# A change to a kernel

A Trainium2 kernel in raw Bass. Each change is traced through the code before it is run; then its result is given, and at the end why.

## The inputs

From the reference program:

~~~python
kernel_name = 'mk_macaron_d1_jaxref_r4_18c11b'
_drawn_inputs = setup_inputs
def setup_inputs(seed: int=0):
    np.random.seed(seed)
    _w = jnp.asarray
    def _L0_attn_setup():
        import jax, jax.numpy as jnp
        import numpy as np
        import math
        E, N, K, R = (256, 16, 4, 64)
        B, L = (2, 512)
        key = jax.random.key(seed)
        ks = jax.random.split(key, 8)
        gn = lambda k, sh, sc: jax.random.normal(k, sh, dtype=jnp.float32) * sc
        W_z = gn(ks[0], (E, E), E ** (-0.5))
        W_params = gn(ks[1], (R + 2 * N, E), E ** (-0.5))
        conv_w = gn(ks[2], (E, 1, K), 0.5)
        dt_std = R ** (-0.5) * 0.1
        W_dt = jax.random.uniform(ks[3], (E, R), jnp.float32, -dt_std, dt_std)
        b_dt = jnp.full((E,), math.log(math.expm1(0.001)), dtype=jnp.float32)
        A_log = jnp.tile(jnp.log(jnp.arange(1, N + 1, dtype=jnp.float32))[None, :], (E, 1))
        D = jnp.ones((E,), dtype=jnp.float32)
        W_out = gn(ks[4], (E, E), E ** (-0.5))
        x = jax.random.normal(ks[5], (B, L, E), dtype=jnp.float32)
        return dict(x=x, W_z=W_z, W_params=W_params, conv_w=conv_w, W_dt=W_dt, b_dt=b_dt, A_log=A_log, D=D, W_out=W_out)
    _L0_attn_in = _L0_attn_setup()
    def _L0_ffn_setup():
        import jax, jax.numpy as jnp
        import numpy as np
        DIM = 256
        HIDDEN = 768
        SCALE = 1.0 / 127.0
        def _dequant(w_int, dtype):
            return w_int.astype(dtype) * jnp.asarray(SCALE, dtype)
        key = jax.random.key(seed)
        k_x, k_g, k_u, k_d = jax.random.split(key, 4)
        x = jax.random.normal(k_x, (4, 512, DIM), dtype=jnp.float32)
        w_gate = jax.random.randint(k_g, (HIDDEN, DIM), -127, 128, dtype=jnp.int32)
        w_up = jax.random.randint(k_u, (HIDDEN, DIM), -127, 128, dtype=jnp.int32)
        w_down = jax.random.randint(k_d, (DIM, HIDDEN), -127, 128, dtype=jnp.int32)
        return {'x': x, 'w_gate': w_gate, 'w_up': w_up, 'w_down': w_down}
    _L0_ffn_in = _L0_ffn_setup()
    _d = {'L0_attn_x': _L0_attn_in['x'], 'L0_attn_W_z': _L0_attn_in['W_z'], 'L0_attn_W_params': _L0_attn_in['W_params'], 'L0_attn_conv_w': _L0_attn_in['conv_w'], 'L0_attn_W_dt': _L0_attn_in['W_dt'], 'L0_attn_b_dt': _L0_attn_in['b_dt'], 'L0_attn_A_log': _L0_attn_in['A_log'], 'L0_attn_D': _L0_attn_in['D'], 'L0_attn_W_out': _L0_attn_in['W_out'], 'L0_ffn_w_gate': _L0_ffn_in['w_gate'], 'L0_ffn_w_up': _L0_ffn_in['w_up'], 'L0_ffn_w_down': _L0_ffn_in['w_down']}
    _x0 = _d['L0_attn_x']
    _d['L0_attn_x'] = jax.random.normal(jax.random.fold_in(jax.random.key(seed), 1), (16, 1024, 256), dtype=_x0.dtype)
    del _x0
    return _d
def setup_inputs(seed=0):
    import zlib
    import numpy as np
    out = dict(_drawn_inputs(seed))
    spreads = {'L0_attn_b_dt': (-6.907255172729492, 0.6), 'L0_attn_D': (1.0, 0.6)}
    factors = {'L0_attn_W_z': 8.0,
     'L0_attn_W_params': 8.0,
     'L0_attn_conv_w': 8.0,
     'L0_attn_W_dt': 8.0,
     'L0_attn_A_log': 8.0,
     'L0_attn_W_out': 8.0}
    for name, (base, spread) in spreads.items():
        noise = np.random.default_rng([zlib.crc32(name.encode()), seed]).standard_normal(out[name].shape)
        drawn = base * np.exp(spread * noise) if base else spread * noise
        out[name] = jnp.asarray(drawn.astype(out[name].dtype))
    for name, factor in factors.items():
        out[name] = (out[name] * factor).astype(out[name].dtype)
    return out
~~~

## The kernel

This version passes the check below. Parts that the changes do not touch are left out, as marked.

~~~python
from contextlib import ExitStack
import numpy as np
import concourse.bass as bass
from concourse import mybir
ALU = mybir.AluOpType
ACT = mybir.ActivationFunctionType
AX_X = mybir.AxisListType.X
F32 = mybir.dt.float32
F32R = mybir.dt.float32r
F16 = mybir.dt.float16
I32 = mybir.dt.int32
P = 128
B, L, E = 16, 1024, 256
HID = 768
N, KW, R = 16, 4, 64
EH = E // P
CH = 512
NC = L // CH
TJ = CH // P
HM = HID // P
AHEAD, DECAYS = 2, 4
TERMS = 2
HIDS = 3
TANHS = 4
BANKS = 6
EPS = 1e-5
A_MIN = 1e-5
XS = 1024.0
Q = 127.0
GATE_HALF = 0.5 / (XS * Q)
H_SCALE = 0.25 / (XS * Q) ** 2
OUT_SCALE = 1.0 / Q
C_ROW, CD_ROW = 64, 96
PROWS = CD_ROW + N
LOOP_FROM, LOOP_TO = 2, 14
AT = {
    "gate": [0.87], "op": [3.88, 3.99, 4.08, 4.42], "ra": [3.44, 4.99, 5.66, 6.46], "dn1": [8.69, 8.72, 15.44, 15.85],
    "rs1": [8.8, 8.9, 16.04, 16.05], "dn2": [22.12, 22.8, 29.25, 31.79], "rs2": [22.88, 23.43, 32.25, 33.28],
    "ln3": [5.25, 9.94], "lr3": [5.75, 9.69], "lx3": [8.74, 12.06], "T3": [9.26, 14.82], "Te3": [9.38, 14.95],
    "Ts3": [11.21, 14.82], "Tl3": [11.26, 15.37], "ln2": [9.7, 16.14], "lr2": [9.64, 15.45], "lx2": [11.19, 17.3],
    "T2": [11.62, 17.93], "Te2": [14.99, 18.7], "ln1": [20.5, 27.62], "lr1": [20.62, 29.25], "lx1": [23.62, 32],
    "T1": [30, 33.76], "Te1": [28.38, 33.37], "Ts1": [30.2, 36.33], "Tl1": [29.38, 42.76], "pm": [18.57, 19.3],
    "pe": [19.2, 19.49], "pl": [20.37], "cv": [19.75, 21.88, 25.25, 26.62], "thcv": [20.44, 22.13, 25.18, 26.25],
    "us": [21.74, 22.69, 26.36, 27.07], "u0": [28.38], "dt": [20.75, 20.12, 24.07, 25.57], "da": [21.5, 20.5, 25.2, 26.07],
    "dl": [22.62, 22.88, 27.57, 27.57], "dp": [22.68, 23.62, 27.64, 28.95], "dt0": [31.18],
    "rm": [26.38, 27.89, 28.38, 30.38], "ai": [29.38, 28.45, 29.75, 34.84], "z": [4.56, 5.69, 4.56, 6.44],
    "thz": [5.68, 5.06, 4.31, 5.68], "zs": [6.56, 6.8, 5.56, 6.68], "gu1": [-2, 7], "gu2": [14, 21], "st": [30, 33.37],
    "ld": [12.51, 14.25], "d": [36.49, 38.99],
    "bc": [-0.1, 0.9, 1.15, 0.9, 1.15, 0.9, 0.9, 0.9, 1.02, 0.9, 0.9, 0.9, 1.52, 0.9, 0.9, 0.9], "cm": [1.4], "ex": [0.02],
}
PACE = {"gu1": 0.9, "gu2": 0.95}
LAGS = {"th": 0.23, "sh": 0.93, "hi": 1.94, "lo": 2.21}
def steps(b):
    ssm, ffn1, ffn2, ln1 = 0 <= b < B, 0 <= b + 1 < B, 0 <= b - 1 < B, 1 <= b + 2 < B
    out = []
    def put(name, i, *ev):
        out.append((AT[name][i], len(out), ev))
    def rows(f, bt):
        for c in range(NC):
            for kind in ("ln", "lr", "lx", "T", "Te") + (("Ts", "Tl") if f != 2 else ()):
                put(f"{kind}{f}", c, kind, f, bt, c)
    def hidden(f, bt):
        for c in range(NC):
            for m in range(HM):
                q = AT[f"gu{f}"][c] + m * PACE[f"gu{f}"]
                for lag, ev in ((0, ("gu",)), (LAGS["th"], ("th", "gu")), (LAGS["sh"], ("sh",)), (LAGS["hi"], ("hi",)),
                                (LAGS["lo"], ("lo",))):
                    out.append((q + lag, len(out), ev + (f, bt, c, m)))
    def down(f, bt):
        for c in range(NC):
            for jp in range(2):
                put(f"dn{f}", 2 * c + jp, "dn", f, bt, c, jp)
                put(f"rs{f}", 2 * c + jp, "rs", f, bt, c, jp)
    if ssm:
        for q in range(2 * N):
            out.append((q, -1, ("scan", b, q // EH, q % EH)))
            out.append((q + AT["cm"][0], len(out), ("cm", b, q // EH, q % EH)))
        for s in range(N):
            out.append((EH * s + AT["bc"][s], len(out), ("bc", b, s)))
        for h in range(EH):
            for c in range(NC):
                put("z", EH * h + c, "z", b, h, c)
                put("thz", EH * h + c, "th", "z", b, h, c)
                put("zs", EH * h + c, "zs", b, h, c)
    for q in range(2 * N):
        row, slot = (b, q + AHEAD) if q + AHEAD < 2 * N else (b + 1, q + AHEAD - 2 * N)
        if 0 <= row < B:
            out.append((q + AT["ex"][0], len(out), ("ex", row, slot // EH, slot % EH)))
    if ffn2:
        put("gate", 0, "gate", b - 1)
        for jp in range(2 * NC):
            put("op", jp, "op", b - 1, jp)
            put("ra", jp, "ra", b - 1, jp)
        rows(3, b - 1)
        hidden(2, b - 1)
        down(2, b - 1)
        for c in range(NC):
            put("st", c, "st", b - 1, c)
    if ffn1:
        hidden(1, b + 1)
        down(1, b + 1)
        rows(2, b + 1)
        for c in range(NC):
            put("pm", c, "pm", b + 1, c)
            put("pe", c, "pe", b + 1, c)
        put("pl", 0, "pl", b + 1)
        for h in range(EH):
            for c in range(NC):
                i = EH * h + c
                put("cv", i, "cv", b + 1, h, c)
                put("thcv", i, "th", "cv", b + 1, h, c)
                put("us", i, "us", b + 1, h, c)
                for kind in ("dt", "da", "dl", "dp", "rm", "ai"):
                    put(kind, i, kind, b + 1, h, c)
            put("d", h, "d", b + 1, h)
        put("u0", 0, "u0", b + 1)
        put("dt0", 0, "dt0", b + 1)
    if ln1:
        for c in range(NC):
            put("ld", c, "ld", b + 2, c)
# ... lines 121 to 126 left out
class Counts:
    def __init__(self):
        self.at, self.bank, self.prev, self.total, self.was = {}, {}, {}, {}, {}
        last = {}
        self.slope = {}
        count, jobs, order = {}, 0, {}
        for b in range(-1, B + 1):
            for ev in steps(b):
                kind = ev[0]
                if kind == "T" and ev[1] != 2:
                    self.was[ev] = last.get(("gu", ev[3]))
                elif kind == "hi":
                    self.was[ev] = last.get("dn")
                elif kind == "lx":
                    self.was[ev] = last.get("T")
                if kind in ("lx", "T"):
                    assert last.get("row", "T") != kind, "rows are normalised and transposed in turns"
                    last["row"] = kind
                if kind == "gu":
                    last["gu", ev[3]] = ev + ("up",)
                elif kind == "dn":
                    last["dn"] = ev
                elif kind == "T":
                    last["T"] = ev + (EH - 1,)
                for job in self.jobs(ev):
                    k = jobs % BANKS
                    self.bank[job] = k
                    self.at["ready", job] = self.at["free", job] = (k, jobs // BANKS + 1)
# ... lines 155 to 163 left out
        one, two = self.total[LOOP_FROM - 1], self.total[LOOP_FROM + 1]
# ... lines 165 to 168 left out
    def jobs(ev):
        kind = ev[0]
        if kind == "gu":
            return [ev + ("gate",), ev + ("up",)]
        if kind == "T":
            return [ev + (h,) for h in range(EH)]
        return [ev] if kind in ("dn", "op", "z", "pm", "cv", "dt", "rm") else []
    @staticmethod
    def increments(ev):
        kind = ev[0]
# ... lines 179 to 182 left out
        if kind == "cm":
            return [("weighted", 1), ("summed", 1)]
        one = {"bc": "c_spread", "gate": "gated", "pe": "c_high", "u0": "u_first", "dt0": "dt_first", "ai": "acc_begun",
               "d": "du", "da": "sp_exp", "dl": "sp_ln", "dp": "sp_sum", "th": "tanh", "hi": "hi",
               "lo": "lo", "lr": "rstd", "Ts": "lowered", "lx": "normed", "ex": "decay", "scan": "scanned"}
        if kind in one:
            return [(one[kind], {"gate": EH, "da": 2, "dp": 3, "dl": 3, "lr": 4, "Ts": EH}.get(kind, 1))]
        if kind in ("ld", "st"):
            return [(f"{kind}{ev[2]}", 16)]
        return []
def macaron_kernel(nc, x, W_z, W_params, conv_w, W_dt, b_dt, A_log, D, W_out, w_gate, w_up, w_down, out):
    K = Counts()
    with ExitStack() as ctx:
        def sb(name, shape, dt=F32):
            return ctx.enter_context(nc.sbuf_tensor(name, shape, dt))
        def sem(name):
            return ctx.enter_context(nc.semaphore(name))
# ... lines 200 to 212 left out
        hid_hi = sb("hid_hi", [P, HM, CH], F16)
        hid_lo = sb("hid_lo", [P, HM, CH], F16)
        zs = sb("zs", [P, EH, L])
# ... lines 216 to 219 left out
        c_parts = [sb(f"c_parts{i}", [P, L], F32R) for i in range(2)]
        ring = sb("ring", [P, DECAYS + 2 + TERMS, L])
        decay, g, cg = ring[:, 0:DECAYS, :], ring[:, DECAYS:DECAYS + 2, :], ring[:, DECAYS + 2:DECAYS + 2 + TERMS, :]
        acc = [sb(f"acc{i}", [P, EH, L]) for i in range(2)]
# ... lines 224 to 257 left out
        work = [ctx.enter_context(nc.psum_tensor(f"work{i}", [P, CH], F32)) for i in range(BANKS)]
        c_bank = ctx.enter_context(nc.psum_tensor("c_bank", [P, L], F32))
        ready = [sem(f"bank_ready{i}") for i in range(BANKS)]
        free = [sem(f"bank_free{i}") for i in range(BANKS)]
        S = {s: sem(s) for s in K.slope}
        w_landed, w_set, w_turned, w_kept = sem("w_landed"), sem("w_set"), sem("w_turned"), sem("w_kept")
        s_ident, s_exp, s_set, s_flag, s_fix = sem("s_ident"), sem("s_exp"), sem("s_set"), sem("s_flag"), sem("s_fix")
        def wait(eng, what, step, turn, less=0, apart=False):
            if (what, step) not in K.at:
                return
            s, n = K.at[what, step]
            n -= less
            if what in ("ready", "free"):
                s, slope = (ready if what == "ready" else free)[s], K.bank_slope
            else:
                s, slope = S[s], K.slope[s]
            if turn is not None:
                n = eng.to_reg(turn * slope + n) if apart else turn * slope + n
                if apart:
                    eng.wait_ge(s_set, 1)
            eng.wait_ge(s, n)
        def wait_before(eng, what, step, back, turn):
            before = K.prev[what, step]
            if len(before) >= back:
                wait(eng, what, before[-back], turn)
        def bank(job):
            return work[K.bank[job]]
        def done(job):
            return ready[K.bank[job]]
        def freed(job):
            return free[K.bank[job]]
        def parts(eng, part):
            for b in range(-1, LOOP_FROM):
                part(b, None)
            with eng.Fori(0, (LOOP_TO - LOOP_FROM) // 2) as turn:
                for b in (LOOP_FROM, LOOP_FROM + 1):
                    part(b, turn)
            for b in range(LOOP_TO, B + 1):
                part(b, None)
        def row(b, turn):
            return b if turn is None else turn * 2 + b
# ... lines 299 to 317 left out
            def part(b, turn):
                for ev in steps(b):
                    if ev[0] == "ld":
                        _, bt, c = ev
                        wait(sp, "free", ("dn", 1, bt - 1, c, 1), turn)
                        src = x[row(bt, turn)].rearrange("(c j p) e -> c p j e", c=NC, p=P)[c]
                        sp.dma_start(x_in[:, c * TJ:(c + 1) * TJ, :], src).then_inc(S[f"ld{c}"], 16)
                    elif ev[0] == "st":
                        _, bt, c = ev
                        wait(sp, "free", ("dn", 2, bt, c, 1), turn)
                        dst = out[row(bt, turn)].rearrange("(c j p) e -> c p j e", c=NC, p=P)[c]
                        sp.dma_start(dst, x_fin[:, c * TJ:(c + 1) * TJ, :]).then_inc(S[f"st{c}"], 16)
# ... lines 330 to 333 left out
        def _(pe):
# ... lines 335 to 337 left out
            def turn_group(blocks):
                nonlocal n
                if n >= BANKS:
                    pe.wait_ge(w_kept, n - BANKS + 1)
                for i, src in enumerate(blocks):
                    k, m = src.shape
                    last = pe.transpose(work[n % BANKS][0:m, i * P:i * P + k], src, ident[0:k, 0:k])
                last.then_inc(w_turned, 1)
                n += 1
# ... lines 347 to 362 left out
            def part(b, turn):
                def take(job):
                    s, n = K.at["free", job]
                    if n > 1:
                        n -= 1
                        pe.wait_ge(free[s], n if turn is None else turn * K.bank_slope + n)
                    return bank(job)
                for ev in steps(b):
# ... lines 371 to 390 left out
                    elif kind == "gu":
                        _, f, bt, c, m = ev
                        wait(pe, "free", ("T", 1 if f == 1 else 3, bt, c, EH - 1), turn)
                        for w, name in ((wg_t, "gate"), (wu_t, "up")):
                            job = ev + (name,)
# ... lines 396 to 401 left out
                    elif kind == "dn":
                        _, f, bt, c, jp = ev
                        wait(pe, "lo", ("lo", f, bt, c, HM - 1), turn)
                        dst = take(ev)
                        for j in range(2):
                            t = (2 * jp + j) * P
                            for m in range(HM):
                                for i, part_ in enumerate((hid_hi, hid_lo)):
                                    last = pe.matmul(dst[:, j * E:(j + 1) * E], part_[:, m, t:t + P], wd_t[:, m, :],
                                                     start=(m == 0 and i == 0), stop=(m == HM - 1 and i == 1))
                        last.then_inc(done(ev), 1)
                    elif kind == "op":
                        _, bt, jp = ev
                        wait(pe, "gated", ("gate", bt), turn)
                        dst = take(ev)
                        for j in range(2):
                            t = (2 * jp + j) * P
                            for h in range(EH):
                                last = pe.matmul(dst[:, j * E:(j + 1) * E], acc[bt % 2][:, h, t:t + P], wo_t[:, h, :],
                                                 start=(h == 0), stop=(h == EH - 1))
# ... lines 422 to 430 left out
                    elif kind == "pm":
                        _, bt, c = ev
                        wait(pe, "free", ("T", 2, bt, c, EH - 2), turn)
                        wait(pe, "free", ("T", 2, bt, c, EH - 1), turn)
                        dst = take(ev)
                        for k in range(EH):
# ... lines 437 to 447 left out
                    elif kind == "dt":
                        _, bt, h, c = ev
                        wait(pe, "c_high", ("pe", bt, c), turn)
                        dst = take(ev)
                        pe.matmul(dst[:], wdt_t[:, h * P:(h + 1) * P], params[0:R + 1, c * CH:(c + 1) * CH],
                                  start=True, stop=True).then_inc(done(ev), 1)
                    elif kind == "rm":
                        _, bt, h, c = ev
                        wait(pe, "c_high", ("pe", bt, c), turn)
                        dst = take(ev)
                        pe.matmul(dst[:], inv_a_t[CD_ROW:CD_ROW + N, h * P:(h + 1) * P],
                                  params[CD_ROW:CD_ROW + N, c * CH:(c + 1) * CH],
                                  start=True, stop=True).then_inc(done(ev), 1)
                    elif kind == "bc":
                        _, bt, s = ev
                        wait(pe, "free", ("pm", bt, NC - 1), turn)
                        if s:
                            wait(pe, "weighted", ("cm", bt, s - 1, EH - 1), turn)
                        else:
                            wait(pe, "weighted", ("cm", bt - 1, N - 1, EH - 1), turn)
                        for c in range(NC):
                            last = pe.matmul(c_bank[:, c * CH:(c + 1) * CH], pick[C_ROW:P, s:s + 1].to_broadcast([P - C_ROW, P]),
                                             c_parts[bt % 2][C_ROW:P, c * CH:(c + 1) * CH], start=True, stop=True)
                        last.then_inc(S["c_spread"], 1)
            parts(pe, part)
        @block.scalar
        def _(act):
            act.wait_ge(w_landed, 16 * 11)
            nc.scalar.activation(a_coef[:], a_coef[:], ACT.Exp).then_inc(s_exp, 1)
            act.wait_ge(w_kept, groups)
            act.wait_ge(s_set, 1)
            def part(b, turn):
                for ev in steps(b):
                    kind = ev[0]
                    if kind == "lx":
                        _, f, bt, c = ev
                        slot = K.at["normed", ev][1] % 2
                        src = {1: x_in, 2: x_mid[bt % 2], 3: x_fin}[f]
                        wait(act, "ready", K.was[ev], turn)
                        wait(act, "rstd", ("lr",) + ev[1:], turn)
                        for j in range(TJ):
# ... lines 489 to 511 left out
                    elif kind == "th":
                        job = ev[1:] + (("gate",) if ev[1] == "gu" else ())
                        wait(act, "ready", job, turn)
                        before = K.prev["tanh", ev]
                        if len(before) == TANHS:
                            was = before[0][1:]
                            wait(act, "free", was + ("gate",) if was[0] == "gu" else was, turn)
                        slot = K.at["tanh", ev][1] % TANHS
                        nc.scalar.activation(tanh[:, slot, :], bank(job)[:], ACT.Tanh,
                                             scale=GATE_HALF if ev[1] == "gu" else 0.5).then_inc(S["tanh"], 1)
                    elif kind == "hi":
                        _, f, bt, c, m = ev
                        wait(act, "free", ("gu",) + ev[1:] + ("up",), turn)
                        if m == 0:
                            wait(act, "ready", K.was[ev], turn)
                        slot = K.at["hi", ev][1] % HIDS
                        nc.scalar.activation(hid_hi[:, m, :], hid[:, slot, :], ACT.Copy).then_inc(S["hi"], 1)
                    elif kind == "pe":
                        _, bt, c = ev
                        job = ("pm", bt, c)
                        wait(act, "ready", job, turn)
                        wait(act, "ready", ("rm", bt - 1, EH - 1, c), turn)
                        wait(act, "c_spread", ("bc", bt - 2, N - 1), turn)
                        src, t = bank(job), slice(c * CH, (c + 1) * CH)
                        nc.scalar.activation(params[0:R, t], src[0:R, :], ACT.Copy)
                        nc.scalar.activation(params[CD_ROW:CD_ROW + N, t], src[CD_ROW:CD_ROW + N, :], ACT.Copy)
                        nc.scalar.activation(c_parts[bt % 2][C_ROW:C_ROW + N, t], src[C_ROW:C_ROW + N, :], ACT.Copy)
                        nc.scalar.activation(c_parts[bt % 2][CD_ROW:CD_ROW + N, t], src[CD_ROW:CD_ROW + N, :],
                                             ACT.Copy).then_inc(S["c_high"], 1)
                    elif kind == "da":
                        _, bt, h, c = ev
                        job = ("dt",) + ev[1:]
                        wait(act, "ready", job, turn)
                        wait(act, "scanned", ("scan", bt - 2, N - 1, EH - 1), turn)
                        y = dt[bt % 2][:, h, 1 + c * CH:1 + (c + 1) * CH]
                        nc.scalar.activation(y, bank(job)[:], ACT.Abs).then_inc(S["sp_exp"], 1)
                        wait(act, "sp_sum", ("dp", bt, h - 1, c) if h else ("dp", bt - 1, EH - 1, c), turn)
                        nc.scalar.activation(sp_r[:, c, :], bank(job)[:], ACT.Relu).then_inc(freed(job), 1)
                        wait(act, "sp_exp", ev, turn, less=1)
                        nc.scalar.activation(y, y, ACT.Exp, scale=-1.0).then_inc(S["sp_exp"], 1)
                    elif kind == "dl":
                        _, bt, h, c = ev
                        wait(act, "sp_exp", ("da", bt, h, c), turn)
                        wait(act, "sp_sum", ("dp", bt, h - 1, c) if h else ("dp", bt - 1, EH - 1, c), turn)
                        nc.scalar.activation(sp_l[:, c, :], dt[bt % 2][:, h, 1 + c * CH:1 + (c + 1) * CH], ACT.Copy,
                                             bias=1.0).then_inc(S["sp_ln"], 1)
# ... lines 558 to 573 left out
        def _(pool):
# ... lines 575 to 580 left out
            def part(b, turn):
                for ev in steps(b):
                    kind = ev[0]
                    if kind == "lr":
# ... lines 585 to 593 left out
                        nc.gpsimd.tensor_tensor(r, r, minus_half[:], ALU.pow).then_inc(S["rstd"], 1)
                        wait(pool, "rstd", ev, turn, less=2)
                        nc.gpsimd.tensor_tensor(shift[:, slot, :], meanvar[:, slot, :, 0], r, ALU.mult).then_inc(S["rstd"], 1)
                        wait(pool, "rstd", ev, turn, less=1, apart=True)
                        nc.gpsimd.tensor_scalar(shift[:, slot, :], shift[:, slot, :], -1.0, None, ALU.mult).then_inc(S["rstd"], 1)
                    elif kind == "lo":
                        m = ev[4]
                        wait(pool, "hi", ("hi",) + ev[1:], turn)
                        slot = K.at["lo", ev][1] % HIDS
                        nc.gpsimd.tensor_tensor(hid_lo[:, m, :], hid[:, slot, :], hid_hi[:, m, :],
                                                ALU.subtract).then_inc(S["lo"], 1)
                    elif kind == "dp":
                        _, bt, h, c = ev
                        y = dt[bt % 2][:, h, 1 + c * CH:1 + (c + 1) * CH]
                        wait(pool, "sp_ln", ("dl", bt, h, c), turn)
                        nc.gpsimd.tensor_tensor(sp_l[:, c, :], sp_l[:, c, :], sp_v[:, c, :],
                                                ALU.subtract).then_inc(S["sp_sum"], 1)
                        wait(pool, "sp_sum", ev, turn, less=2)
                        nc.gpsimd.tensor_tensor(y, sp_l[:, c, :], y, ALU.add).then_inc(S["sp_sum"], 1)
                        wait(pool, "sp_sum", ev, turn, less=1)
                        nc.gpsimd.tensor_tensor(y, sp_r[:, c, :], y, ALU.add).then_inc(S["sp_sum"], 1)
                    elif kind == "gate":
                        _, bt = ev
                        for h in range(EH):
                            wait(pool, "summed", ("cm", bt, N - 1, h), turn)
                            if h == 0:
                                wait(pool, "free", ("z", bt, EH - 1, NC - 1), turn)
                            nc.gpsimd.tensor_tensor(acc[bt % 2][:, h, :], acc[bt % 2][:, h, :], zs[:, h, :],
                                                    ALU.mult).then_inc(S["gated"], 1)
                    elif kind == "cm":
                        _, bt, s, h = ev
                        if s == 0 and h == 0:
                            wait(pool, "acc_begun", ("ai", bt, EH - 1, NC - 1), turn)
                        wait(pool, "weighted", ev, turn)
                        wait_before(pool, "summed", ev, 2, turn)
                        slot = K.at["weighted", ev][1] % TERMS
                        nc.gpsimd.tensor_tensor(acc[bt % 2][:, h, :], acc[bt % 2][:, h, :], cg[:, slot, :],
                                                ALU.add).then_inc(S["summed"], 1)
                    elif kind == "d":
                        _, bt, h = ev
                        if h == 0:
                            wait(pool, "u_first", ("u0", bt), turn)
                        wait(pool, "scanned", ("scan", bt - 1, N - 1, h), turn)
                        nc.gpsimd.tensor_tensor(du[:, h, :], u[bt % 2][:, h, 1:1 + L], u[bt % 2][:, h, 0:L],
                                                ALU.subtract).then_inc(S["du"], 1)
            parts(pool, part)
        @block.vector
        def _(dve):
            own = 0
            def then(ins):
                nonlocal own
                own += 1
                ins.then_inc(w_set, 1)
                dve.wait_ge(w_set, own)
# ... lines 648 to 676 left out
            def keep(copies):
                nonlocal n
                dve.wait_ge(w_turned, n + 1)
                for dst, src in copies(work[n % BANKS]):
                    last = nc.vector.tensor_copy(dst, src)
                last.then_inc(w_kept, 1)
                n += 1
# ... lines 684 to 704 left out
            def program(with_tiny):
                def part(b, turn):
                    for ev in steps(b):
# ... lines 708 to 740 left out
                        elif kind == "rs":
# ... lines 742 to 746 left out
                            nc.vector.scalar_tensor_tensor(
                                dst[:, t, :].rearrange("p j e -> p (j e)"), bank(job)[:], OUT_SCALE,
                                src[:, t, :].rearrange("p j e -> p (j e)"), ALU.mult, ALU.add).then_inc(freed(job), 1)
                        elif kind == "ra":
                            _, bt, jp = ev
                            job = ("op", bt, jp)
                            t = slice(2 * jp, 2 * jp + 2)
                            wait(dve, f"st{jp // 2}", ("st", bt - 1, jp // 2), turn)
                            wait(dve, "ready", job, turn)
                            nc.vector.tensor_tensor(
                                x_fin[:, t, :].rearrange("p j e -> p (j e)"), bank(job)[:],
                                x_mid[bt % 2][:, t, :].rearrange("p j e -> p (j e)"), ALU.add).then_inc(freed(job), 1)
                        elif kind == "zs":
                            _, bt, h, c = ev
                            job = ("z",) + ev[1:]
                            wait(dve, "tanh", ("th",) + job, turn)
                            wait(dve, "gated", ("gate", bt - 1), turn)
                            nc.vector.scalar_tensor_tensor(zs[:, h, c * CH:(c + 1) * CH], tanh[:, K.at["tanh", ("th",) + job][1] % TANHS, :], 1.0,
                                                           bank(job)[:], ALU.add, ALU.mult).then_inc(freed(job), 1)
                        elif kind == "pl":
                            _, bt = ev
                            for c in range(NC):
                                job = ("pm", bt, c)
                                wait(dve, "c_high", ("pe", bt, c), turn)
                                low = c_parts[bt % 2][CD_ROW:CD_ROW + N, c * CH:(c + 1) * CH]
                                nc.vector.tensor_tensor(low, bank(job)[CD_ROW:CD_ROW + N, :], low.bitcast(F32),
                                                        ALU.subtract).then_inc(freed(job), 1)
                        elif kind == "us":
                            _, bt, h, c = ev
                            job = ("cv",) + ev[1:]
                            wait(dve, "tanh", ("th",) + job, turn)
                            wait(dve, "du", ("d", bt - 2, EH - 1), turn)
                            nc.vector.scalar_tensor_tensor(u[bt % 2][:, h, 2 + c * CH:2 + (c + 1) * CH],
                                                           tanh[:, K.at["tanh", ("th",) + job][1] % TANHS, :], 1.0, bank(job)[:],
                                                           ALU.add, ALU.mult).then_inc(freed(job), 1)
                        elif kind == "u0":
                            _, bt = ev
                            wait(dve, "free", ("cv", bt, EH - 1, 0), turn)
                            nc.vector.tensor_copy(u[bt % 2][:, :, 1:2], u[bt % 2][:, :, 2:3]).then_inc(S["u_first"], 1)
                        elif kind == "dt0":
                            _, bt = ev
                            wait(dve, "sp_sum", ("dp", bt, EH - 1, NC - 1), turn)
                            nc.vector.tensor_copy(dt[bt % 2][:, :, 0:1], dt[bt % 2][:, :, 1:2]).then_inc(S["dt_first"], 1)
                        elif kind == "ai":
                            _, bt, h, c = ev
# ... lines 792 to 800 left out
                        elif kind == "scan":
# ... lines 802 to 810 left out
                            if not with_tiny:
                                scan.then_inc(S["scanned"], 1)
                                continue
                            _, k = K.at["scanned", ev]
                            at = 4 * (k - 1) if turn is None else turn * (4 * K.slope["scanned"]) + 4 * (k - 1)
                            scan.then_inc(s_fix, 1)
                            before = K.prev["weighted", ("cm",) + ev[1:]][-TERMS:]
                            if len(before) == TERMS:
                                wait(dve, "summed", before[0], turn)
                            v = cg[:, K.at["weighted", ("cm",) + ev[1:]][1] % TERMS, :]
                            nc.vector.scalar_tensor_tensor(v, dt[bt % 2][:, h, 0:L], tiny[:, h, s:s + 1], u[bt % 2][:, h, 1:1 + L],
                                                           ALU.mult, ALU.mult).then_inc(s_fix, 1)
                            dve.wait_ge(s_fix, at + 2)
                            nc.vector.tensor_tensor_scan(v, decay[:, a, :], v, 0.0, ALU.mult, ALU.add).then_inc(s_fix, 1)
                            dve.wait_ge(s_fix, at + 3)
                            nc.vector.tensor_scalar(g[:, i, :], g[:, i, :], kept[:, h, s:s + 1], None, ALU.mult).then_inc(s_fix, 1)
                            dve.wait_ge(s_fix, at + 4)
                            nc.vector.tensor_tensor(g[:, i, :], g[:, i, :], v, ALU.add).then_inc(S["scanned"], 1)
                        elif kind == "cm":
                            _, bt, s, h = ev
                            i, k = K.at["weighted", ev][1] % 2, K.at["weighted", ev][1] % TERMS
                            wait(dve, "scanned", ("scan",) + ev[1:], turn)
                            wait(dve, "c_spread", ("bc", bt, s), turn)
                            was = K.prev["weighted", ev][-TERMS:]
                            if len(was) == TERMS:
                                wait(dve, "summed", was[0], turn)
                            nc.vector.scalar_tensor_tensor(cg[:, k, :], g[:, i, :], inv_a[:, h, s:s + 1], c_bank[:],
                                                           ALU.mult, ALU.mult).then_inc(S["weighted"], 1)
                parts(dve, part)
            with dve.If(n_tiny > 0):
# ... lines 841 to 843 left out
INS = ("L0_attn_x", "L0_attn_W_z", "L0_attn_W_params", "L0_attn_conv_w", "L0_attn_W_dt", "L0_attn_b_dt", "L0_attn_A_log",
       "L0_attn_D", "L0_attn_W_out", "L0_ffn_w_gate", "L0_ffn_w_up", "L0_ffn_w_down")
def kernel(**inputs):
    import concourse.bacc as bacc
    from concourse.bass_utils import run_bass_kernel_spmd
    nc = bacc.Bacc("TRN2", target_bir_lowering=False, num_devices=1, dynamic_dma_scratch_size=1024)
    arrays, args = {}, []
    for name in INS:
        a = np.ascontiguousarray(inputs[name])
        arrays[name] = a
        args.append(nc.dram_tensor(name, a.shape, mybir.dt.from_np(a.dtype), kind="ExternalInput").ap())
    out = nc.dram_tensor("out", (B, L, E), F32, kind="ExternalOutput").ap()
    macaron_kernel(nc, *args, out)
    return run_bass_kernel_spmd(nc, [arrays], core_ids=[0]).results[0]["out"]
~~~

## The check

Each version is built for the chip and then run in the instruction-level simulator with its race detector on. The run must end, and the outputs must be finite and agree with the reference within bounds. A version can fail by a data race, a semaphore race, a deadlock, NaN or inf, wrong values, a read of memory that it has not written, or a refusal by the build. The simulator fills memory that was never written with NaN and refuses most reads of bytes that still belong to an earlier tile.

## Change 1, to the kernel above

~~~diff
--- before.py
+++ after.py
@@ -34,63 +34,72 @@
 PROWS = CD_ROW + N
 LOOP_FROM, LOOP_TO = 2, 14
 AT = {
-    "gate": [0.87], "op": [3.88, 3.99, 4.08, 4.42], "ra": [3.44, 4.99, 5.66, 6.46], "dn1": [8.69, 8.72, 15.44, 15.85],
-    "rs1": [8.8, 8.9, 16.04, 16.05], "dn2": [22.12, 22.8, 29.25, 31.79], "rs2": [22.88, 23.43, 32.25, 33.28],
-    "ln3": [5.25, 9.94], "lr3": [5.75, 9.69], "lx3": [8.74, 12.06], "T3": [9.26, 14.82], "Te3": [9.38, 14.95],
-    "Ts3": [11.21, 14.82], "Tl3": [11.26, 15.37], "ln2": [9.7, 16.14], "lr2": [9.64, 15.45], "lx2": [11.19, 17.3],
-    "T2": [11.62, 17.93], "Te2": [14.99, 18.7], "ln1": [20.5, 27.62], "lr1": [20.62, 29.25], "lx1": [23.62, 32],
-    "T1": [30, 33.76], "Te1": [28.38, 33.37], "Ts1": [30.2, 36.33], "Tl1": [29.38, 42.76], "pm": [18.57, 19.3],
-    "pe": [19.2, 19.49], "pl": [20.37], "cv": [19.75, 21.88, 25.25, 26.62], "thcv": [20.44, 22.13, 25.18, 26.25],
-    "us": [21.74, 22.69, 26.36, 27.07], "u0": [28.38], "dt": [20.75, 20.12, 24.07, 25.57], "da": [21.5, 20.5, 25.2, 26.07],
-    "dl": [22.62, 22.88, 27.57, 27.57], "dp": [22.68, 23.62, 27.64, 28.95], "dt0": [31.18],
-    "rm": [26.38, 27.89, 28.38, 30.38], "ai": [29.38, 28.45, 29.75, 34.84], "z": [4.56, 5.69, 4.56, 6.44],
-    "thz": [5.68, 5.06, 4.31, 5.68], "zs": [6.56, 6.8, 5.56, 6.68], "gu1": [-2, 7], "gu2": [14, 21], "st": [30, 33.37],
-    "ld": [12.51, 14.25], "d": [36.49, 38.99],
-    "bc": [-0.1, 0.9, 1.15, 0.9, 1.15, 0.9, 0.9, 0.9, 1.02, 0.9, 0.9, 0.9, 1.52, 0.9, 0.9, 0.9], "cm": [1.4], "ex": [0.02],
+    "scan0": [0.4, 0.4], "cm": [1.4], "bc": [0.6], "ex": [0.02], "db": [-0.9, 15.1], "gate": [17.5, 0.87],
+    "ld": [12.5, 14.25], "ln1": [20.5, 27.6], "gu1": [-2.0, 7.0], "dn1": [8.7, 9.0, 15.4, 15.7],
+    "ln2": [9.7, 16.1], "pm": [18.6, 19.3], "cv": [19.75, 21.9, 25.25, 26.6], "dt": [20.1, 20.75, 24.0, 25.5],
+    "d": [30.0, 31.0], "u0": [27.4], "dt0": [31.2], "rm": [27.5, 28.2, 28.9, 30.4], "z": [4.5, 5.0, 5.5, 6.4],
+    "op": [3.9, 4.2, 4.5, 4.8], "ln3": [5.5, 12.3], "gu2": [14.0, 21.0], "dn2": [22.1, 22.8, 29.2, 30.0],
+    "st": [30.0, 33.4],
 }
 PACE = {"gu1": 0.9, "gu2": 0.95}
-LAGS = {"th": 0.23, "sh": 0.93, "hi": 1.94, "lo": 2.21}
+LAG = {
+    "th": [0.23], "sh": [0.6], "hi": [1.2], "lo": [1.5],
+    "lr1": [0.4, 0.4], "lx1": [2.0, 2.0], "T1": [3.0, 3.0], "Te1": [3.2, 3.2], "Ts1": [3.3, 3.3], "Tl1": [3.4, 3.4],
+    "lr2": [0.4, 0.4], "lx2": [1.2, 1.2], "T2": [1.8, 1.8], "Te2": [2.0, 2.0],
+    "lr3": [0.4, 0.4], "lx3": [1.6, 1.6], "T3": [2.2, 2.2], "Te3": [2.4, 2.4], "Ts3": [2.5, 2.5], "Tl3": [2.6, 2.6],
+    "rs1": [0.3, 0.3, 0.3, 0.3], "rs2": [0.3, 0.3, 0.3, 0.3], "ra": [0.3, 0.3, 0.3, 0.3],
+    "thz": [0.23, 0.23, 0.23, 0.23], "zs": [0.6, 0.6, 0.6, 0.6], "pe": [0.3, 0.3], "pl": [0.6, 0.6],
+    "thcv": [0.23, 0.23, 0.23, 0.23], "us": [0.6, 0.6, 0.6, 0.6],
+    "da": [0.5, 0.5, 0.5, 0.5], "dl": [2.0, 2.0, 2.0, 2.0], "dp": [2.5, 2.5, 2.5, 2.5], "ai": [0.6, 0.6, 0.6, 0.6],
+}
 def steps(b):
     ssm, ffn1, ffn2, ln1 = 0 <= b < B, 0 <= b + 1 < B, 0 <= b - 1 < B, 1 <= b + 2 < B
     out = []
+    def at(t, *ev):
+        out.append((t, len(out), ev))
     def put(name, i, *ev):
-        out.append((AT[name][i], len(out), ev))
+        at(AT[name][i], *ev)
+    def after(name, lag, i, *ev):
+        at(AT[name][i] + LAG[lag][i], *ev)
     def rows(f, bt):
         for c in range(NC):
-            for kind in ("ln", "lr", "lx", "T", "Te") + (("Ts", "Tl") if f != 2 else ()):
-                put(f"{kind}{f}", c, kind, f, bt, c)
+            put(f"ln{f}", c, "ln", f, bt, c)
+            for kind in ("lr", "lx", "T", "Te") + (("Ts", "Tl") if f != 2 else ()):
+                after(f"ln{f}", f"{kind}{f}", c, kind, f, bt, c)
     def hidden(f, bt):
         for c in range(NC):
             for m in range(HM):
                 q = AT[f"gu{f}"][c] + m * PACE[f"gu{f}"]
-                for lag, ev in ((0, ("gu",)), (LAGS["th"], ("th", "gu")), (LAGS["sh"], ("sh",)), (LAGS["hi"], ("hi",)),
-                                (LAGS["lo"], ("lo",))):
-                    out.append((q + lag, len(out), ev + (f, bt, c, m)))
+                at(q, "gu", f, bt, c, m)
+                at(q + LAG["th"][0], "th", "gu", f, bt, c, m)
+                for kind in ("sh", "hi", "lo"):
+                    at(q + LAG[kind][0], kind, f, bt, c, m)
     def down(f, bt):
         for c in range(NC):
             for jp in range(2):
                 put(f"dn{f}", 2 * c + jp, "dn", f, bt, c, jp)
-                put(f"rs{f}", 2 * c + jp, "rs", f, bt, c, jp)
+                after(f"dn{f}", f"rs{f}", 2 * c + jp, "rs", f, bt, c, jp)
     if ssm:
-        for q in range(2 * N):
-            out.append((q, -1, ("scan", b, q // EH, q % EH)))
-            out.append((q + AT["cm"][0], len(out), ("cm", b, q // EH, q % EH)))
-        for s in range(N):
-            out.append((EH * s + AT["bc"][s], len(out), ("bc", b, s)))
+        for q in range(EH * N):
+            h, s = q // N, q % N
+            out.append((q + (AT["scan0"][h] if s == 0 else 0), -1, ("scan", b, s, h)))
+            at(q + AT["cm"][0], "cm", b, s, h)
+            at(q + AT["bc"][0], "bc", b, s, h)
+        put("gate", 0, "gate", b, 0)
         for h in range(EH):
             for c in range(NC):
                 put("z", EH * h + c, "z", b, h, c)
-                put("thz", EH * h + c, "th", "z", b, h, c)
-                put("zs", EH * h + c, "zs", b, h, c)
-    for q in range(2 * N):
-        row, slot = (b, q + AHEAD) if q + AHEAD < 2 * N else (b + 1, q + AHEAD - 2 * N)
+                after("z", "thz", EH * h + c, "th", "z", b, h, c)
+                after("z", "zs", EH * h + c, "zs", b, h, c)
+    for q in range(EH * N):
+        row, slot = (b, q + AHEAD) if q + AHEAD < EH * N else (b + 1, q + AHEAD - EH * N)
         if 0 <= row < B:
-            out.append((q + AT["ex"][0], len(out), ("ex", row, slot // EH, slot % EH)))
+            at(q + AT["ex"][0], "ex", row, slot % N, slot // N)
     if ffn2:
-        put("gate", 0, "gate", b - 1)
+        put("gate", 1, "gate", b - 1, 1)
         for jp in range(2 * NC):
             put("op", jp, "op", b - 1, jp)
-            put("ra", jp, "ra", b - 1, jp)
+            after("op", "ra", jp, "ra", b - 1, jp)
         rows(3, b - 1)
         hidden(2, b - 1)
         down(2, b - 1)
@@ -102,16 +111,19 @@
         rows(2, b + 1)
         for c in range(NC):
             put("pm", c, "pm", b + 1, c)
-            put("pe", c, "pe", b + 1, c)
-        put("pl", 0, "pl", b + 1)
+            after("pm", "pe", c, "pe", b + 1, c)
+            after("pm", "pl", c, "pl", b + 1, c)
         for h in range(EH):
             for c in range(NC):
                 i = EH * h + c
                 put("cv", i, "cv", b + 1, h, c)
-                put("thcv", i, "th", "cv", b + 1, h, c)
-                put("us", i, "us", b + 1, h, c)
-                for kind in ("dt", "da", "dl", "dp", "rm", "ai"):
-                    put(kind, i, kind, b + 1, h, c)
+                after("cv", "thcv", i, "th", "cv", b + 1, h, c)
+                after("cv", "us", i, "us", b + 1, h, c)
+                put("dt", i, "dt", b + 1, h, c)
+                for kind in ("da", "dl", "dp"):
+                    after("dt", kind, i, kind, b + 1, h, c)
+                put("rm", i, "rm", b + 1, h, c)
+                after("rm", "ai", i, "ai", b + 1, h, c)
             put("d", h, "d", b + 1, h)
         put("u0", 0, "u0", b + 1)
         put("dt0", 0, "dt0", b + 1)
@@ -186,7 +198,7 @@
                "d": "du", "da": "sp_exp", "dl": "sp_ln", "dp": "sp_sum", "th": "tanh", "hi": "hi",
                "lo": "lo", "lr": "rstd", "Ts": "lowered", "lx": "normed", "ex": "decay", "scan": "scanned"}
         if kind in one:
-            return [(one[kind], {"gate": EH, "da": 2, "dp": 3, "dl": 3, "lr": 4, "Ts": EH}.get(kind, 1))]
+            return [(one[kind], {"da": 2, "dp": 3, "dl": 3, "lr": 4, "Ts": EH}.get(kind, 1))]
         if kind in ("ld", "st"):
             return [(f"{kind}{ev[2]}", 16)]
         return []
@@ -412,7 +424,7 @@
                         last.then_inc(done(ev), 1)
                     elif kind == "op":
                         _, bt, jp = ev
-                        wait(pe, "gated", ("gate", bt), turn)
+                        wait(pe, "gated", ("gate", bt, EH - 1), turn)
                         dst = take(ev)
                         for j in range(2):
                             t = (2 * jp + j) * P
@@ -459,10 +471,12 @@
                                   params[CD_ROW:CD_ROW + N, c * CH:(c + 1) * CH],
                                   start=True, stop=True).then_inc(done(ev), 1)
                     elif kind == "bc":
-                        _, bt, s = ev
+                        _, bt, s, h = ev
                         wait(pe, "free", ("pm", bt, NC - 1), turn)
                         if s:
-                            wait(pe, "weighted", ("cm", bt, s - 1, EH - 1), turn)
+                            wait(pe, "weighted", ("cm", bt, s - 1, h), turn)
+                        elif h:
+                            wait(pe, "weighted", ("cm", bt, N - 1, h - 1), turn)
                         else:
                             wait(pe, "weighted", ("cm", bt - 1, N - 1, EH - 1), turn)
                         for c in range(NC):
@@ -531,7 +545,7 @@
                         job = ("pm", bt, c)
                         wait(act, "ready", job, turn)
                         wait(act, "ready", ("rm", bt - 1, EH - 1, c), turn)
-                        wait(act, "c_spread", ("bc", bt - 2, N - 1), turn)
+                        wait(act, "c_spread", ("bc", bt - 2, N - 1, EH - 1), turn)
                         src, t = bank(job), slice(c * CH, (c + 1) * CH)
                         nc.scalar.activation(params[0:R, t], src[0:R, :], ACT.Copy)
                         nc.scalar.activation(params[CD_ROW:CD_ROW + N, t], src[CD_ROW:CD_ROW + N, :], ACT.Copy)
@@ -613,17 +627,16 @@
                         wait(pool, "sp_sum", ev, turn, less=1)
                         nc.gpsimd.tensor_tensor(y, sp_r[:, c, :], y, ALU.add).then_inc(S["sp_sum"], 1)
                     elif kind == "gate":
-                        _, bt = ev
-                        for h in range(EH):
-                            wait(pool, "summed", ("cm", bt, N - 1, h), turn)
-                            if h == 0:
-                                wait(pool, "free", ("z", bt, EH - 1, NC - 1), turn)
-                            nc.gpsimd.tensor_tensor(acc[bt % 2][:, h, :], acc[bt % 2][:, h, :], zs[:, h, :],
-                                                    ALU.mult).then_inc(S["gated"], 1)
+                        _, bt, h = ev
+                        wait(pool, "summed", ("cm", bt, N - 1, h), turn)
+                        for c in range(NC):
+                            wait(pool, "free", ("z", bt, h, c), turn)
+                        nc.gpsimd.tensor_tensor(acc[bt % 2][:, h, :], acc[bt % 2][:, h, :], zs[:, h, :],
+                                                ALU.mult).then_inc(S["gated"], 1)
                     elif kind == "cm":
                         _, bt, s, h = ev
-                        if s == 0 and h == 0:
-                            wait(pool, "acc_begun", ("ai", bt, EH - 1, NC - 1), turn)
+                        if s == 0:
+                            wait(pool, "acc_begun", ("ai", bt, h, NC - 1), turn)
                         wait(pool, "weighted", ev, turn)
                         wait_before(pool, "summed", ev, 2, turn)
                         slot = K.at["weighted", ev][1] % TERMS
@@ -760,17 +773,16 @@
                             _, bt, h, c = ev
                             job = ("z",) + ev[1:]
                             wait(dve, "tanh", ("th",) + job, turn)
-                            wait(dve, "gated", ("gate", bt - 1), turn)
+                            wait(dve, "gated", ("gate", bt - 1, h), turn)
                             nc.vector.scalar_tensor_tensor(zs[:, h, c * CH:(c + 1) * CH], tanh[:, K.at["tanh", ("th",) + job][1] % TANHS, :], 1.0,
                                                            bank(job)[:], ALU.add, ALU.mult).then_inc(freed(job), 1)
                         elif kind == "pl":
-                            _, bt = ev
-                            for c in range(NC):
-                                job = ("pm", bt, c)
-                                wait(dve, "c_high", ("pe", bt, c), turn)
-                                low = c_parts[bt % 2][CD_ROW:CD_ROW + N, c * CH:(c + 1) * CH]
-                                nc.vector.tensor_tensor(low, bank(job)[CD_ROW:CD_ROW + N, :], low.bitcast(F32),
-                                                        ALU.subtract).then_inc(freed(job), 1)
+                            _, bt, c = ev
+                            job = ("pm", bt, c)
+                            wait(dve, "c_high", ("pe", bt, c), turn)
+                            low = c_parts[bt % 2][CD_ROW:CD_ROW + N, c * CH:(c + 1) * CH]
+                            nc.vector.tensor_tensor(low, bank(job)[CD_ROW:CD_ROW + N, :], low.bitcast(F32),
+                                                    ALU.subtract).then_inc(freed(job), 1)
                         elif kind == "us":
                             _, bt, h, c = ev
                             job = ("cv",) + ev[1:]
@@ -830,7 +842,7 @@
                             _, bt, s, h = ev
                             i, k = K.at["weighted", ev][1] % 2, K.at["weighted", ev][1] % TERMS
                             wait(dve, "scanned", ("scan",) + ev[1:], turn)
-                            wait(dve, "c_spread", ("bc", bt, s), turn)
+                            wait(dve, "c_spread", ("bc", bt, s, h), turn)
                             was = K.prev["weighted", ev][-TERMS:]
                             if len(was) == TERMS:
                                 wait(dve, "summed", was[0], turn)
~~~

### Trace

1. The hunks, in order.
 - `AT`, `LAG`: most event times are redrawn. Consumers now sit at a lag behind producers; `hi` goes from 1.94 to 1.2, `lo` from 2.21 to 1.5, `sh` from 0.93 to 0.6. `"db"` is added.
 - `steps`: scans run h-major, `q = h*N + s`. There is one `bc` per (s, h), one `gate` per h and one `pl` per c.
 - `increments`: `gate` counts 1 on `gated`.
 - PE: `op` waits for `("gate", bt, EH - 1)`; `bc` gets new predecessors on `c_bank`.
 - ACT: `pe` waits for the last `bc` of row bt-2, before `c_parts` is rewritten.
 - Pool: `gate` handles one half of `acc` and `zs`; `cm` waits for `ai` of its own h.
 - DVE: `zs`, `pl` and `cm` take the new keys.

2. Does the alternation assertion survive? The `lx`/`T` times in a step are 7.1/7.7 (row set 3, c=0), 10.9/11.5 (set 2), 13.9/14.5, 17.3/17.9, 22.5/23.5 (set 1) and 29.6/30.6. They alternate, so `assert last.get("row", "T") != kind` holds. The name `"db"` is never passed to `put` in the printed `steps`, so it is inert.

3. Single `c_bank` with 32 broadcasts per row. At q=0, `bc` waits for `cm` (bt-1, 15, 1). At q=1 (s=1, h=0) it waits for (0, 0). At q=16 (s=0, h=1) it takes the `elif h:` branch and waits for (15, 0). At q=31 it waits for (14, 1). Each predecessor is exactly the previous reader in `cm` order q+1.4. DVE `cm` waits for its own `("bc", bt, s, h)` at q+0.6. The writes and reads of the bank are ordered both ways by `weighted` and `c_spread`.

4. `c_parts` reuse. The last `bc` of a row is now (N-1, EH-1), and `pe` names it for row bt-2, the same parity. `pl` runs at 19.2 and 19.9, after `pe` at 18.9 and 19.6. `bc` waits for `free` of pm c=1, incremented by the second `pl`. The first is ahead of it on DVE, whose queue the Trainium skill's PSUM page states as strict FIFO. `bc` reads both halves only in the next step.

5. Gate and `zs`. Gate h=0 is at 17.5, after `cm` q=15 at 16.4 and `zs` at 5.1 and 5.6. Gate h=1 is at 0.87 of the next step, after `cm` q=31 at 32.4. `zs` of the next row waits for `("gate", bt - 1, h)`, the reader of that half. The total on `gated` is still two per row, one per event, and `op` waits for h=1, which follows h=0 on Pool. For h=0, both z frees c=0,1 are waited. These accesses close.

6. `cm` and `ai`. `wait(pool, "acc_begun", ("ai", bt, h, NC - 1), turn)` is made at q=0 and q=16. The `ai` times are 28.1, 28.8, 29.5 and 31.0, in (h, c) order, so the count for (h, 1) covers (h, 0). `d` at 30 and 31 waits for the last scan of its h in the previous row, correct under h-major. How the scan itself waits for `du` is in left-out lines, so nothing is claimed there.

7. `u0` at 27.4 follows the last `us` at 27.2. `dt0` at 31.2 follows the last `dp` at 28.0. `da` h=1, c=0 at 24.5 needs `dp` h=0, c=0 at 22.6; c=1 at 26.0 needs 23.25. No printed wait here points forward.

8. The hidden buffers: is each overwrite of `hid_hi` held behind the matmuls that read it? There is one buffer, `hid_hi = sb("hid_hi", [P, HM, CH], F16)`, with no index for c or f. The reader is `dn`, taking `part_[:, m, t:t + P]` for all six m. The writer is `hi`, guarded only at m=0 by `wait(act, "ready", K.was[ev], turn)`, where `self.was[ev] = last.get("dn")` is the latest `dn` earlier in the schedule. Safety therefore depends on `hi` m=0 of the new chunk sorting after both `dn` events of the old chunk.

9. Numbers for FFN 1, chunk 0 to 1. Before: `hi` c=1, m=0 was at 7+1.94=8.94, and `dn1` c=0 at 8.69 and 8.72, so `was` named the second `dn`. After: `hi` is at 7+1.2=8.2, and `dn1` c=0 at 8.7 and 9.0. `last["dn"]` at 8.2 is thus a `dn` of an earlier step. In step -1 no `dn` has occurred, so `was` is None and `wait` returns because `("ready", None)` is not in `K.at`.

10. Does another chain order them? `hi` m=0 waits for `free` of its gu `up` job, produced on PE at 7.0, before `dn` at 8.7. ACT events placed before 8.2 include `th` m=0 at 7.23 and `th` m=1 at 8.13, whose gu are at 7.0 and 7.9, also before 8.7. A `TANHS` slot wait names a bank freed by an even earlier event. Nothing there needs `dn` c=0. In the other direction, `dn` waits for `("lo", f, bt, c, HM - 1)` of chunk 0, at 2.5+1.5=4.0, which does not hold back chunk 1. A count above the threshold passes as well. So the ACT write to `hid_hi[:, 0, :]` and the PE read of the same bytes are unordered.

11. `hid_lo` has the same fault. `lo` c=1, m=0 is at 8.5, before `dn` 8.7, and its printed wait is only `("hi",) + ev[1:]`. The Pool write inherits no order against those matmuls.

12. Remaining transitions. FFN 1 chunk 1 to FFN 2 chunk 0: `hi` at 14+1.2=15.2 against `dn1` at 15.4 and 15.7, both unprotected; before it was 15.94 against 15.85. FFN 2 chunk 0 to 1: `hi` at 22.2 against `dn2` at 22.1 and 22.8, so jp=1 is unprotected. FFN 2 chunk 1 to the next step: `dn2` at 29.2 and 30.0, `hi` at -0.8 of the following step, protected.

13. Deadlock check for the fault: removing an ordering creates no wait cycle, and `dn` counts are still reached. Bank pressure: `gu` banks are two per 0.9 with `sh` at +0.6. Around 4.5 there are op 3.9, 4.2, 4.5, 4.8 and z 4.5, 5.0; `ra` frees at +0.3 and `zs` at +0.6, so six jobs never pass before the first is freed.

14. Weighing. The h-major restructuring of `bc`, `cm`, `gate` and `pl` closes. The shortened `hi` lag makes `K.was` name the wrong `dn`, leaving `hid_hi` and `hid_lo` overwritten without order against PE reads, from step -1 on and on every schedule. Wrong values may follow from the same overlap, but the race detector should report first. Left-out lines of `__init__` might hold another assertion; nothing printed indicates it. The forecast is a data race on the hidden buffers.

Verdict before the run: it fails with a data race (chance of passing: 3 in 100).

### Result

The version failed with a data race.

~~~text
RaceCondition: Single-core race (core 0)
WRITE(hid_hi) without proper synchronization with prior op READ(hid_hi) which is PE instruction #136, but this WRITE is only synchronized with PE instructions through #131.
Prior Instruction I-360 :  PE Matmult wait:S[bank_free2]>=3 out=[dt.float32@work2_set:[[512, 128], [1, 256]]] in=[dt.float16@wd_t_set:[[1536, 128], [1, 256]], dt.float16@hid_hi_set:[[3072, 128], [1, 128]]] start_tensor_calc=True stop_tensor_calc=False tile_size=(128, 128) tile_position=(0, 0) 
Current Instruction I-5232 : ACT Activation wait:S[bank_free5]>=3 out=[dt.float16@hid_hi_set:[[3072, 128], [1, 512]]] in=[dt.float32@hid_set+512:[[1536, 128], [1, 512]], 0, 1, 0] func=ActivationFunctionType.Copy  update:S[hi]++1
~~~

## Trying a fix

Steps 8 to 11: bank_free5>=3 is the `up` wait; slot 1 (hid_set+512) fits the seventh `hi`, chunk 1's m=0. `K.was` must name `dn` jp=1, so the lags return and `dn1` goes below 8.94. Likely also: `ex` at 30.02 waits for `dt0` at 31.2, behind `Ts1`.

~~~diff
--- before.py
+++ after.py
@@ -36,7 +36,7 @@
 AT = {
     "scan0": [0.4, 0.4], "cm": [1.4], "bc": [0.6], "ex": [0.02], "db": [-0.9, 15.1], "gate": [17.5, 0.87],
-    "ld": [12.5, 14.25], "ln1": [20.5, 27.6], "gu1": [-2.0, 7.0], "dn1": [8.7, 9.0, 15.4, 15.7],
+    "ld": [12.5, 14.25], "ln1": [20.5, 27.6], "gu1": [-2.0, 7.0], "dn1": [8.7, 8.72, 15.4, 15.7],
     "ln2": [9.7, 16.1], "pm": [18.6, 19.3], "cv": [19.75, 21.9, 25.25, 26.6], "dt": [20.1, 20.75, 24.0, 25.5],
-    "d": [30.0, 31.0], "u0": [27.4], "dt0": [31.2], "rm": [27.5, 28.2, 28.9, 30.4], "z": [4.5, 5.0, 5.5, 6.4],
+    "d": [30.0, 31.0], "u0": [27.4], "dt0": [29.9], "rm": [27.5, 28.2, 28.9, 30.4], "z": [4.5, 5.0, 5.5, 6.4],
     "op": [3.9, 4.2, 4.5, 4.8], "ln3": [5.5, 12.3], "gu2": [14.0, 21.0], "dn2": [22.1, 22.8, 29.2, 30.0],
     "st": [30.0, 33.4],
@@ -44,5 +44,5 @@
 PACE = {"gu1": 0.9, "gu2": 0.95}
 LAG = {
-    "th": [0.23], "sh": [0.6], "hi": [1.2], "lo": [1.5],
+    "th": [0.23], "sh": [0.6], "hi": [1.94], "lo": [2.21],
     "lr1": [0.4, 0.4], "lx1": [2.0, 2.0], "T1": [3.0, 3.0], "Te1": [3.2, 3.2], "Ts1": [3.3, 3.3], "Tl1": [3.4, 3.4],
     "lr2": [0.4, 0.4], "lx2": [1.2, 1.2], "T2": [1.8, 1.8], "Te2": [2.0, 2.0],
~~~

The first `hi` of each chunk falls at 8.94, 15.94 and 22.94, behind `dn` at 8.72, 15.7 and 22.8; `lo` follows `hi`. The last `lo` of each chunk still precedes its `dn`. `dt0` at 29.9 follows `dp` at 28.0 and precedes `ex`, which likely removes a wait cycle through `Te1` and `Ts1`. Left-out waits in `scan`, `ai` and `T`, written for s-major order, may hide another fault. Chance of passing: 66 in 100.

The patched version failed with a data race.

~~~text
RaceCondition: Single-core race (core 0)
READ(acc0) without proper synchronization with prior op WRITE(acc0) which is Pool instruction #60, but this READ is only synchronized with Pool instructions through #59.
Prior Instruction I-7777 :  PL TensorTensor wait:S[weighted]>=1 out=[dt.float32@acc0_set:[[2048, 128], [1, 1024]]] in=[dt.float32@acc0_set:[[2048, 128], [1, 1024]], dt.float32@ring_set+7168:[[8192, 128], [1, 1024]]] op=AluOpType.add  update:S[summed]++1
Current Instruction I-7781 :  PL TensorTensor wait:S[weighted]>=2 out=[dt.float32@acc0_set:[[2048, 128], [1, 1024]]] in=[dt.float32@acc0_set:[[2048, 128], [1, 1024]], dt.float32@ring_set+6144:[[8192, 128], [1, 1024]]] op=AluOpType.add  update:S[summed]++1
~~~

### A second try, on top of the first

The run no longer reports the race on `hid_hi`; a race that it hid now shows, so the first cause held for its message. The new message names two Pool adds into `acc0`, at offset 0 both times: weighted>=1 is `cm` at s=0, h=0 and weighted>=2 is s=1, h=0. The second reads what the first writes, Pool instruction #60, and is synchronized only through #59. The line is `wait_before(pool, "summed", ev, 2, turn)`. In s-major order the add two back had the same h. Change 1 made `cm` h-major in `steps`, so the same half is now added to by the `cm` directly before. The repair has to wait one `summed` step back. The two-deep waits on `cg` go by slot, with TERMS = 2, and stay right.

~~~diff
--- before.py
+++ after.py
@@ -639,5 +639,5 @@
                             wait(pool, "acc_begun", ("ai", bt, h, NC - 1), turn)
                         wait(pool, "weighted", ev, turn)
-                        wait_before(pool, "summed", ev, 2, turn)
+                        wait_before(pool, "summed", ev, 1, turn)
                         slot = K.at["weighted", ev][1] % TERMS
                         nc.gpsimd.tensor_tensor(acc[bt % 2][:, h, :], acc[bt % 2][:, h, :], cg[:, slot, :],
~~~

Each add now waits for the preceding add's increment, so all sixteen adds into one half are chained, and the switch to h=1 is covered too. The awaited `cm` is earlier in Pool's own queue, so no cycle arises, and no count changes. The `gate` reads already wait for the last add of their h. The risk is a further fault behind this one, in left-out waits of `scan`, `ai` or `ex`. Chance of passing: 74 in 100.

The patched version passed the check.

The run confirms the patched version as a whole, which was not run on a chip. The patch orders both pairs that the messages report. It gives up the short `hi` and `lo` lags. It also makes the add at q=16, and the add at q=0 of every row after the first, wait for an add with which it shares no bytes. The first try guessed at left-out lines in moving `dt0`; no run tested that hunk alone, so it is not proven. Its forecast's "first `hi` of each chunk" omits FFN 1 chunk 0, at -0.06.

## Why change 1 failed

The deciding rule is in the code: the wait before overwriting `hid_hi` names the latest `dn` that sorts before it in the schedule. Before the change that was the old chunk's second `dn`, its last reader. The Trainium skill's overview says that engines run in parallel and that unsynchronised shared access is a hazard, so a chip can be harmed too (not run).

The second fault has a rule of its own. `wait_before` counts events back in schedule order and knows nothing of halves. An add reads and writes its half of `acc`, so the checker wants it to wait on the last add into that half. While h alternated, two back was that add; with h outermost it is one back. The checker asks for this wait even between two instructions of one engine.

The trace in hindsight. The forecast was right. Steps 8 to 10 decided it; the `hid_lo` overwrite of step 11 was not reported, though the same retiming orders it.

False is step 14: "The h-major restructuring of `bc`, `cm`, `gate` and `pl` closes". Step 6 looked at `acc_begun` and not at the adds' wait on `summed`. The first try's run, with the hidden buffers ordered, showed that the checker objects; the patched version waits one back. For a chip it is less clear. The Trainium skill's GPSIMD Engine Reference gives the hazard between consecutive Pool instructions for partitions that a different core wrote, and here both adds start at the same partition, so each core reads only rows that it wrote itself. The second try's hunk may therefore only quiet the check; the order on `hid_hi` and `hid_lo` is what a chip needs.

The bank-pressure claim in step 13 was only sampled around 4.5.

To carry over. When event times are redrawn in a kernel whose waits name "the latest earlier event", recompute for every chunk change whether the overwrite still sorts after the last reader. When a loop order is swapped, recheck each wait that counts a fixed number of events back.
